# A change to a kernel

A Trainium2 kernel in raw Bass. Each change is traced through the code before it is run; then its result is given, and at the end why.

## The inputs

From the reference program:

~~~python
kernel_name = 'mk_xattn_ffn_d1_seqx_r2_876ec2'
~~~

The reference program's inputs, by name, type and shape:

~~~text
x: float32 [4, 1024, 512]
ctx_1024: float32 [4, 2048, 512]
mask_BxS_bf1: bool [4, 1024]
L0_xattn_W_q: float32 [512, 512]
L0_xattn_W_k: float32 [512, 512]
L0_xattn_W_v: float32 [512, 512]
L0_xattn_W_o: float32 [512, 512]
L0_ffn_rhs: float32 [512, 512]
~~~

## The kernel

This version passes the check below. Parts that the changes do not touch are left out, as marked.

~~~python
import math
from contextlib import ExitStack
import concourse.bass as bass
from concourse import mybir
F32, F32R, BF16, U8, I32 = mybir.dt.float32, mybir.dt.float32r, mybir.dt.bfloat16, mybir.dt.uint8, mybir.dt.int32
ALU, ACT, AX = mybir.AluOpType, mybir.ActivationFunctionType, mybir.AxisListType
B, SQ, SK, D, H = 4, 1024, 2048, 512, 16
DH = D // H
G = 4
P = 128
KC = D // P
QB = 512
KT = SK // P
STEPS = 2 * KT
LAG = 2
RING = 4
CTX_HALF = 256
ROWS = 256
EPS = 1e-5
ROUND = 1.5 * 2 ** 23
CLIP = 50.0
SAFE_NORMS = 0.96 * CLIP * CLIP * DH
CREDIT = 1
THIRDS = 3
BOTH = {
# ... lines 26 to 33 left out
    24: [("N", 2, "q"), ("V", 1, 0, 0)], 25: [("whole", 1), ("V", 1, 0, 1)], 26: [("V", 1, 0, 2), ("bound",)],
    27: [("next_orows",), ("T", 1), ("V", 1, 1, 0)], 28: [("V", 1, 1, 1)], 29: [("V", 1, 1, 2), ("flag",)],
    30: [("F", 1), ("split", 2)],
}
ALONE = {
    0: [("load_raw", 1), ("load_x", 1), ("K", 0, 0)], 1: [("load_raw", 2), ("K", 0, 1)],
    2: [("K", 0, 2), ("stats", 0)], 3: [("K", 0, 3), ("apply", 0)], 4: [("X", 0), ("stats", 1), ("V", 0, 0, 0)],
    5: [("N", 0, "k"), ("apply", 1), ("X", 1)], 6: [("load_x", 2), ("Q", 0)], 7: [("Q", 1)], 8: [("Q", 2)], 9: [("Q", 3)],
    10: [("split", 1), ("V", 0, 1, 0)], 11: [("N", 2, "q")],
    12: [("K", 1, 0)], 13: [("K", 1, 1)], 14: [("K", 1, 2)], 15: [("K", 1, 3)],
    16: [("split", 2), ("V", 1, 0, 0)], 17: [("N", 1, "k"), ("bound",), ("V", 1, 1, 0), ("flag",)],
}
for at, done in tuple(ALONE.items()):
    ALONE[at] = [q for p in done for q in ([p[:-1] + (third,) for third in range(THIRDS)] if p[0] == "V" else [p])]
PIECES = "KVXQOTFN"
SOON = "KQN"
STAGE_C = ("O", "T", "F", "next_orows", "load_xr", "quant", "whole")
DIRECT = (4, 8)
class Segment:
    def __init__(self, a, b, c, prev, more, batches, parts, direct=(), last_a=False):
        self.a, self.b, self.c = a, b, c
        self.prev = prev
        self.last_a = last_a
        self.more = more
        self.batches, self.parts = batches, parts
        self.n = (batches[1] - batches[0]) * (parts[1] - parts[0])
        self.plan = BOTH if b else ALONE
        assert all(kt < KT - RING for kt in direct)
        self.direct = direct
        self.added = [kt for kt in range(KT) if kt not in direct]
        self.adds = len(self.added) - 1
    def at(self, slot):
        return [p for p in self.plan.get(slot, []) if (self.c if p[0] in STAGE_C else self.a)]
    def pieces(self, slot):
        return [p for p in self.at(slot) if p[0] in PIECES]
    def tiles(self):
        out = []
        for slot in range(STEPS):
            for p in self.pieces(slot):
                if p[0] not in "VO" or p[-1] == 0:
                    out.append(p[:-1] if p[0] in "VO" else p)
        return out
    def nth(self, *tile):
        return self.tiles().index(tile) + 1
    def adds_to(self, kt):
        return max(self.added.index(kt), 1) if kt in self.added else None
SEGMENTS = [
# ... lines 81 to 89 left out
    Segment(0, 0, 0, 1, 0, (4, 5), (0, 1)),
]
FIRST_B, FIRST_C = (min(s for s, g in enumerate(SEGMENTS) if on(g)) for on in (lambda g: g.b, lambda g: g.c))
for before, segment in zip(SEGMENTS, SEGMENTS[1:]):
    segment.direct_before = before.direct
    assert segment.n == 1 or not segment.prev or segment.direct == before.direct
COUNTS = {
    "x_loaded": (32, 0, 0), "raw_loaded": (32, 0, 0), "orows_loaded": (0, 0, 32), "xr_loaded": (0, 0, 32),
    "k_loaded0": (0, 64, 0), "k_loaded1": (0, 64, 0), "k_loaded2": (0, 64, 0), "k_loaded3": (0, 64, 0),
    "v_loaded0": (0, 16, 0), "v_loaded1": (0, 16, 0), "v_loaded2": (0, 16, 0), "v_loaded3": (0, 16, 0),
    "q_loaded0": (0, 64, 0), "q_loaded1": (0, 64, 0),
    "hi_stored0": (96, 0, 0), "hi_stored1": (96, 0, 0), "lo_stored0": (96, 0, 0), "lo_stored1": (96, 0, 0),
    "v_stored": (64, 0, 0), "o_stored": (0, 64, 0), "y_stored": (0, 0, 32),
    "bound_gathered": (16, 0, 0),
    "denoms_spread": (0, 32, 0), "recips_stored": (0, 32, 0), "recips_loaded": (0, 32, 0),
    "scores_full": (0, 64, 0), "step_summed": (0, 32, 0), "acc_summed": (0, 2, 0),
    "tile_full": (21, 0, 6),
    "squared": (12, 0, 0),
    "exp_done": (0, 64, 0), "ctx_hi_done": (2, 0, 0), "hi_done": (14, 0, 0), "v_copied": (4, 0, 0), "qT_copied": (0, 0, 2),
    "denoms_copied": (0, 2, 0), "sums_copied": (0, 2, 0),
    "norms_read": (3, 0, 0), "bound_ready": (1, 0, 0), "flag_ready": (1, 0, 0),
    "probs_ready": (0, 64, 0), "add_done": (0, None, 0), "ctx_split": (2, 0, 0), "lo_done": (14, 0, 0), "recips_ready": (0, 2, 0),
    "dve_chain": (7, 0, 14), "var_ready": (2, 0, 2), "xn_ready": (2, 0, 0),
    "x1_done": (0, 0, 2), "rounded": (0, 0, 2), "q8_ready": (0, 0, 2), "y_scaled": (0, 0, 2),
    "rstd_ready": (2, 0, 2), "y_added": (0, 0, 2),
    "attn_normed": (0, 4, 0), "attn_split": (0, 2, 0),
}
class Counter:
    def __init__(self, sems, s, it):
        self.sems, self.it, self.s = sems, it, s
        self.seg = SEGMENTS[s] if s < len(SEGMENTS) else None
    def per(self, name, seg):
        a, b, c = COUNTS[name]
        if name == "add_done":
            b = 4 * seg.adds
        return a * seg.a + b * seg.b + c * seg.c
    def wait_alone(self, eng, name, k):
        self.wait(eng, name, k)
        eng.sem_inc(self.sems["waits_alone"], 1)
    def wait(self, eng, name, k):
        base = CREDIT + sum(self.per(name, g) * g.n for g in SEGMENTS[:self.s]) + k
        if self.seg is None or self.seg.n == 1:
            if base >= 1:
                eng.wait_ge(self.sems[name], base)
            return
        per = self.per(name, self.seg)
        assert base >= 1, (name, k, self.s)
        eng.wait_ge(self.sems[name], self.it * per + base if per else base)
def program(nc, x, ctxT, mask, wqT, wkT, wvT, woT, rhsT, out):
    es = ExitStack()
    with es:
        def sb(name, shape, dt=F32):
            return es.enter_context(nc.sbuf_tensor(name, shape, dt))
        def pb(name, shape, dt=F32):
            return es.enter_context(nc.psum_tensor(name, shape, dt))
        def sem(name):
            return es.enter_context(nc.semaphore(name))
        k_parts = nc.dram_tensor("k_parts", (B * G, 2, P, SK), F32).ap()
        q_parts = nc.dram_tensor("q_parts", (B * G, 2, P, SQ), F32).ap()
        v_parts = nc.dram_tensor("v_parts", (B * G, P, KT, P), F32).ap()
        o_parts = nc.dram_tensor("o_parts", (B * G, 2, P, SQ), F32).ap()
        recip_row = nc.dram_tensor("recip_row", (G, QB), F32).ap()
# ... lines 152 to 163 left out
        q_stack = sb("q_stack", [P, 2, G, QB], F32R)
        v_sb = sb("v_sb", [P, KT, P])
        probs = sb("probs", [P, RING, G, QB])
        acc = sb("acc", [P, G, QB])
        raw = sb("raw", [P, KC, CTX_HALF])
        ctx_hi = sb("ctx_hi", [P, KC, CTX_HALF], F32R)
        ctx_lo = sb("ctx_lo", [P, KC, CTX_HALF], F32R)
        stage_hi = sb("stage_hi", [P, 2, ROWS], F32R)
        stage_lo = sb("stage_lo", [P, 2, ROWS], F32R)
        v_stage = sb("v_stage", [P, D])
        row_hi = sb("row_hi", [P, KC, ROWS], F32R)
        row_lo = sb("row_lo", [P, KC, ROWS], F32R)
        x_in = sb("x_in", [P, D])
# ... lines 177 to 180 left out
        stats = sb("stats", [P, 6])
# ... lines 182 to 195 left out
        head_sum = sb("head_sum", [P, G, H], BF16)
# ... lines 197 to 201 left out
        rhs_raw = acc
        rhs_q8 = [(xr, normed)[c // 2][:, :].bitcast(BF16)[:, c % 2 * D:(c % 2 + 1) * D] for c in range(KC)]
        scale_diag = denoms
        ones_sq = sums[:, 0:P]
        split_alone = k_stack[:, :, :, :].rearrange("p a h t -> p a (h t)")[:, 0, :].rearrange("p (n k t) -> p n k t", n=2, k=KC)
        alone = v_sb[:, :, :].rearrange("p a b -> p (a b)")
        v_squares = v_stage[:, :].bitcast(BF16).rearrange("p (m t) -> p m t", m=KC)
        class Buffers:
            def __init__(self, seg, t):
                self.raw, self.hi, self.lo, self.x_in, self.squares = raw, ctx_hi, ctx_lo, x_in[:, :], v_squares
                if not seg.b:
                    self.squares = alone[:, 3 * D:4 * D].bitcast(BF16).rearrange("p (m t) -> p m t", m=KC)
                    if t == 1:
                        self.raw = alone[:, 0:KC * CTX_HALF].rearrange("p (k t) -> p k t", k=KC)
                        self.hi, self.lo = split_alone[:, 0], split_alone[:, 1]
                        self.x_in = alone[:, 2 * D:3 * D]
        scores = pb("scores", [P, 4, QB])
        wsum = pb("wsum", [P, QB])
# ... lines 220 to 222 left out
        sems = {n: sem(n) for n in names}
# ... lines 224 to 230 left out
        NCONST = 6
        def runs(eng, body, between):
            for s, seg in enumerate(SEGMENTS):
                if s in (FIRST_B, FIRST_C):
                    between(Counter(sems, s, 0))
                if seg.n == 1:
                    body(seg, Counter(sems, s, 0), 0)
                else:
                    with eng.Fori(0, seg.n) as it:
                        body(seg, Counter(sems, s, it), it)
        TAIL = SQ // P
# ... lines 242 to 254 left out
        def load_rows(sp, c):
            for part in range(2):
                sp.dma_start(t_rows[c % 2][part][:, :, :].bitcast(F32),
                             o_parts[(B - 1) * G:B * G, part, :, c * ROWS:(c + 1) * ROWS].rearrange("g p t -> p g t")) \
                    .then_inc(ts[f"rows_loaded{c}"], 16)
        def load_residuals(sp, ct, half):
            if half == 0:
                ct.wait_alone(sp, "step_summed", -LAG)
                ct.wait_alone(sp, "add_done", -1)
            sp.dma_start(t_x[:, half * 4:half * 4 + 4, :], x[first_tile + half * 4:first_tile + half * 4 + 4, :, :].rearrange("t p d -> p t d")) \
                .then_inc(ts[f"x_loaded{half}"], 16)
        def last_rows_sync(sp):
            t_start.wait_alone(sp, "o_stored", 0)
            for c in range(G // 2, G):
                sp.wait_ge(ts["o_full"], 2 * (c - 1))
                load_rows(sp, c)
            for t in range(TAIL):
                sp.wait_ge(ts["y_added"], t + 1)
                sp.dma_start(out[first_tile + t, :, :], t_n[:, t, :]).then_inc(ts["y_stored"], 16)
            sp.wait_ge(ts["y_stored"], 16 * TAIL)
            t_start.wait_alone(sp, "y_stored", 0)
        def last_rows_tensor(pe, three_passes):
            t_start.wait(pe, "exp_done", 0)
            def project(t):
                if t % 2 == 0:
                    pe.wait_ge(ts[f"rows_loaded{t // 2}"], 32)
                if t >= 4:
                    pe.wait_ge(ts["x1_done"], t - 3)
                hi, lo = t_rows[t // 2 % 2]
                rows = slice(t % 2 * P, (t % 2 + 1) * P)
                three_passes(scores[:, t % 4, :], (lambda kc: hi[:, kc, rows], lambda kc: lo[:, kc, rows]),
                             (lambda kc: w_hi["o"][:, kc, :], lambda kc: w_lo["o"][:, kc, :]), None).then_inc(ts["o_full"], 1)
            def transpose(t):
                pe.wait_ge(ts["q8_ready"], t + 1)
                if t >= 2:
                    pe.wait_ge(ts["qT_copied"], t - 1)
                for kc in range(KC):
                    last = nc.tensor.transpose(tile[:, t % 2, 0:QB // 2].bitcast(BF16)[:, kc * P:(kc + 1) * P],
                                               t_q8[:, t, kc * P:(kc + 1) * P], ident_bf[:, :])
                last.then_inc(ts["t_full"], 1)
            def feed_forward(t):
                pe.wait_ge(ts["qT_copied"], t + 1)
                if t >= 2:
                    pe.wait_ge(ts["y_scaled"], t - 1)
                elif t == 0:
                    t_start.wait(pe, "sums_copied", 0)
                for kc in range(KC):
                    last = nc.tensor.matmul((wsum, dsum)[t % 2][:, :], t_qT[:, t, kc, :], rhs_q[:, kc, :],
                                            start=(kc == 0), stop=(kc == KC - 1))
                last.then_inc(ts["f_full"], 1)
# ... lines 305 to 311 left out
            def apply(t):
                act.wait_ge(ts["shifted"], t + 1)
                nc.scalar.activation(t_n[:, t, :], t_x[:, t, :], ACT.Identity, bias=t_var[:, t:t + 1], scale=t_rstd[:, t:t + 1]) \
                    .then_inc(ts["applied"], 1)
            def whole(t):
                act.wait_ge(ts["rounded"], t + 1)
                nc.scalar.activation(t_q8[:, t, :], t_n[:, t, :], ACT.Copy, bias=-ROUND).then_inc(ts["q8_ready"], 1)
            def copy(t):
                act.wait_ge(ts["t_full"], t + 1)
                nc.scalar.copy(t_qT[:, t, :, :], tile[:, t % 2, 0:QB // 2].bitcast(BF16).rearrange("p (k t) -> p k t", k=KC)) \
                    .then_inc(ts["qT_copied"], 1)
# ... lines 323 to 328 left out
            def link(ins):
                nonlocal chain
                chain += 1
                ins.then_inc(ts["chain"], 1)
                dve.wait_ge(ts["chain"], chain)
            def residual(t):
                dve.wait_ge(ts[f"x_loaded{t // 4}"], 16)
                dve.wait_ge(ts["o_full"], t + 1)
                nc.vector.scalar_tensor_tensor(t_x[:, t, :], scores[:, t % 4, :], mask_f[:, first_tile + t:first_tile + t + 1],
                                               t_x[:, t, :], ALU.mult, ALU.add).then_inc(ts["x1_done"], 1)
                dve.wait_ge(ts["x1_done"], t + 1)
                link(nc.vector.bn_stats(t_stats[:, t, :], t_x[:, t, :]))
                link(nc.vector.bn_aggr(t_mean_var[:, t, :], t_stats[:, t, :]))
                nc.vector.tensor_scalar(t_var[:, t:t + 1], t_mean_var[:, t, 1:2], EPS, None, ALU.add).then_inc(ts["var_ready"], 1)
            def shift(t):
                dve.wait_ge(ts["rstd_ready"], t + 1)
                nc.vector.tensor_scalar(t_var[:, t:t + 1], t_rstd[:, t:t + 1], t_mean_var[:, t, 0:1], -1.0, ALU.mult, ALU.mult) \
                    .then_inc(ts["shifted"], 1)
            def quantise(t):
                dve.wait_ge(ts["applied"], t + 1)
                link(nc.vector.tensor_reduce(t_amax[:, t:t + 1], t_n[:, t, :], AX.X, ALU.max, apply_absolute_value=True))
                link(nc.vector.tensor_scalar(t_scale[:, t:t + 1], t_amax[:, t:t + 1], 1e-12, 1.0 / 127.0, ALU.max, ALU.mult))
                link(nc.vector.reciprocal(t_inv[:, t:t + 1], t_scale[:, t:t + 1]))
                nc.vector.tensor_scalar(t_n[:, t, :], t_n[:, t, :], t_inv[:, t:t + 1], ROUND, ALU.mult, ALU.add).then_inc(ts["rounded"], 1)
            def scale(t):
                dve.wait_ge(ts["f_full"], t + 1)
                nc.vector.scalar_tensor_tensor(t_n[:, t, :], (wsum, dsum)[t % 2][:, :], t_scale[:, t:t + 1], rhs_scale[:, :],
                                               ALU.mult, ALU.mult).then_inc(ts["y_scaled"], 1)
# ... lines 357 to 365 left out
            def power(t):
                pool.wait_ge(ts["var_ready"], t + 1)
                nc.gpsimd.tensor_tensor(t_rstd[:, t:t + 1], t_var[:, t:t + 1], minus_half[:, :], ALU.pow).then_inc(ts["rstd_ready"], 1)
            def add(t):
                pool.wait_ge(ts["y_scaled"], t + 1)
                nc.gpsimd.tensor_tensor(t_n[:, t, :], t_n[:, t, :], t_x[:, t, :], ALU.add).then_inc(ts["y_added"], 1)
# ... lines 372 to 379 left out
        def _(sp):
# ... lines 381 to 386 left out
            def load_last():
                sp.dma_start(rhs_raw[:, :, :], rhsT).then_inc(rhs_loaded, 16)
                sp.dma_start(mask_u8[:, :], mask).then_inc(mask_loaded, 16)
            def load_k(c, j, quarter):
                src = k_parts[bass.ds(j, 1), :, :, quarter * 4 * P:(quarter + 1) * 4 * P]
                for part in range(2):
                    for twice in range(2):
                        at = 64 * twice + 32 * part
                        sp.dma_start(k_stack[at:at + DH, quarter, :, :].bitcast(F32),
                                     src[:, part].rearrange("o (h d) t -> d (o h) t", d=DH)).then_inc(sems[f"k_loaded{quarter}"], 16)
            def load_v(j, quarter):
                sp.dma_start(v_sb[:, 4 * quarter:4 * quarter + 4, :],
                             v_parts[bass.ds(j, 1), :, 4 * quarter:4 * quarter + 4, :].rearrange("o p t n -> p (o t) n")) \
                    .then_inc(sems[f"v_loaded{quarter}"], 16)
            def load_q(j, qb):
                src = q_parts[bass.ds(j, 1), :, :, qb * QB:(qb + 1) * QB]
                for r in range(4):
                    sp.dma_start(q_stack[DH * r:DH * r + DH, qb, :, :].bitcast(F32),
                                 src[:, r // 2].rearrange("o (h d) t -> d (o h) t", d=DH)).then_inc(sems[f"q_loaded{qb}"], 16)
            def load_raw(dst, rows, half):
                sp.dma_start(dst, ctxT[bass.ds(rows, 1), :, :, half * CTX_HALF:(half + 1) * CTX_HALF].rearrange("o p k t -> p (o k) t")) \
                    .then_inc(sems["raw_loaded"], 16)
            def load_orows(b, c):
                for part, dst in ((0, row_hi), (1, row_lo)):
                    sp.dma_start(dst[:, :, :].bitcast(F32),
                                 o_parts[bass.ds((b - 1) * G, G), part, :, bass.ds(c * ROWS, ROWS)].rearrange("g p t -> p g t")) \
                        .then_inc(sems["orows_loaded"], 16)
            def iteration(seg, ct, b, c):
                j = b * G + c
                seen_hi = seen = stage = 0
                n_tile = {"V": 0}
                for slot in range(STEPS):
                    for p in seg.at(slot):
                        kind, t = p[0], p[-1]
                        if kind == "load_raw" and not (t == 2 and seg.last_a):
                            ct.wait_alone(sp, "ctx_split", t if seg.b else t - 1)
                            load_raw(Buffers(seg, t).raw[:, :, :], j + G + t // 2, t % 2)
                        elif kind == "next_orows":
# ... lines 425 to 437 left out
                            sp.dma_start(safe_row[:, :], safe[:, :]).then_inc(sems["bound_gathered"], 16)
                        elif kind == "load_x" and not (t == 2 and seg.last_a):
                            ct.wait_alone(sp, "tile_full", seg.nth("X", t - 1) if seg.b else 0 if t == 1 else seg.nth("X", 0))
                            sp.dma_start(Buffers(seg, t).x_in, x[bass.ds((j + G) * 2 + t, 1), :, :].rearrange("o p d -> p (o d)")) \
                                .then_inc(sems["x_loaded"], 16)
                    if slot == 0 and seg.b:
                        for n in ("hi_stored0", "hi_stored1", "lo_stored0", "lo_stored1", "v_stored"):
                            ct.wait_alone(sp, n, 0)
                        ct.wait_alone(sp, "scores_full", 0)
                        load_k(ct, j, 3)
                        load_q(j, 1)
                    if slot == 2 and seg.b:
                        ct.wait_alone(sp, "step_summed", 0)
# ... lines 451 to 462 left out
                    for first, k, on in ((0, 0, seg.prev), (KT, 1, seg.b)):
# ... lines 464 to 470 left out
                        if slot == first + 5:
                            ct.wait_alone(sp, "recips_ready", k)
                            sp.dma_start(recip_row.rearrange("h (a j) -> (h a) j", j=G * QB // P), recip_c[:, :]).then_inc(sems["recips_stored"], 16)
                        if slot == first + 6:
# ... lines 475 to 483 left out
                                    .then_inc(sems["o_stored"], 16)
                    for p in seg.pieces(slot):
                        kind = p[0]
                        if kind in "KQX":
                            seen_hi += 1
                        if kind in "KQ":
                            s = stage % 2
                            if kind == "K":
                                m, dst, width, at = p[2], k_parts, CTX_HALF, c * 2 * CTX_HALF + p[1] * CTX_HALF
                            else:
                                m, dst, width, at = p[1], q_parts, ROWS, c * ROWS
                            for part, ready, src, n in ((0, "hi_done", stage_hi, f"hi_stored{s}"), (1, "lo_done", stage_lo, f"lo_stored{s}")):
                                ct.wait_alone(sp, ready, seen_hi)
                                sp.dma_start(dst[bass.ds((b + 1) * G + m, 1), part, :, bass.ds(at, width)].rearrange("o p t -> (o p) t"),
                                             src[:, s, :].bitcast(F32)).then_inc(sems[n], 16)
                            stage += 1
                        if kind == "V" and p[3] == THIRDS - 1:
                            n_tile["V"] += 1
                            ct.wait_alone(sp, "v_copied", n_tile["V"])
                            sp.dma_start(v_parts[bass.ds((b + 1) * G, G), :, bass.ds(c * 4 + p[1] * 2 + p[2], 1), :].rearrange("g p o n -> p g (o n)"),
                                         v_stage[:, :].rearrange("p (g n) -> p g n", g=G)).then_inc(sems["v_stored"], 16)
                        if kind == "F":
                            ct.wait_alone(sp, "y_added", p[1] + 1)
                            sp.dma_start(out[bass.ds((j - G) * 2 + p[1], 1), :, :].rearrange("o p d -> p (o d)"), normed[:, :]) \
                                .then_inc(sems["y_stored"], 16)
            for s, seg in enumerate(SEGMENTS):
                if s == 0:
                    load_last()
                if s == len(SEGMENTS) - 1:
                    load_residuals(sp, Counter(sems, s, 0), 0)
                if s == FIRST_B:
                    first = Counter(sems, s, 0)
                    for n in ("hi_stored0", "hi_stored1", "lo_stored0", "lo_stored1", "v_stored"):
                        first.wait_alone(sp, n, 0)
                    for quarter in range(3):
                        load_k(first, 0, quarter)
                        if quarter == 0:
                            load_q(0, 0)
                        load_v(0, quarter)
# ... lines 523 to 539 left out
        def _(pe):
            pe.wait_ge(const_made, NCONST)
            pe.wait_ge(w_done, 3)
            def three_passes(dst, stat, mov, third):
                (sh, sl), (mh, ml) = stat, mov
                todo = [(kc, s, m) for kc in range(KC) for s, m in ((sh, mh), (sl, mh), (sh, ml))]
                size = len(todo) // THIRDS
                lo, hi = (0, len(todo)) if third is None else (third * size, (third + 1) * size)
                for n in range(lo, hi):
                    kc, s, m = todo[n]
                    last = nc.tensor.matmul(dst, s(kc), m(kc), start=(n == 0), stop=(n == len(todo) - 1))
                return last
            def body(seg, ct, it):
# ... lines 553 to 576 left out
                def scores_of(n):
                    qb, kt = divmod(n, KT)
                    if kt == 0:
                        ct.wait(pe, f"q_loaded{qb}", 64)
                    if qb == 0 and kt % 4 == 0:
                        ct.wait(pe, f"k_loaded{kt // 4}", 64)
                    for pair in range(2):
                        ct.wait(pe, "exp_done", 2 * n + pair - 1)
                        for h in (2 * pair, 2 * pair + 1):
                            last = nc.tensor.matmul(scores[:, h, :], k_stack[:, kt // 4, h, (kt % 4) * P:(kt % 4 + 1) * P],
                                                    q_stack[:, qb, h, :], start=True, stop=True)
                        last.then_inc(sems["scores_full"], 1)
# ... lines 589 to 609 left out
                for slot in range(STEPS):
                    if seg.b:
                        scores_of(slot)
                    for p in seg.pieces(slot):
# ... lines 614 to 626 left out
                        if kind == "K":
                            _, hf, m = p
                            ct.wait(pe, "ctx_split", hf + 1)
                            cols = slice(m * P, (m + 1) * P)
                            last = three_passes(tile[:, bank, 0:CTX_HALF],
                                                (lambda kc: w_hi["k"][:, kc, cols], lambda kc: w_lo["k"][:, kc, cols]),
                                                (lambda kc: ctx.hi[:, kc, :], lambda kc: ctx.lo[:, kc, :]), third)
                        elif kind == "V":
                            _, hf, t_, _h = p
                            ct.wait(pe, "ctx_split", hf + 1)
                            rows = slice(t_ * P, (t_ + 1) * P)
                            last = three_passes(tile[:, bank, :],
# ... lines 639 to 644 left out
                        elif kind == "Q":
                            m = p[1]
                            ct.wait(pe, "lo_done", lo_x1[0])
                            cols = slice(m * P, (m + 1) * P)
                            last = three_passes(tile[:, bank, 0:ROWS],
# ... lines 650 to 660 left out
                                last = nc.tensor.transpose(tile[:, bank, 0:QB // 2].bitcast(BF16)[:, kc * P:(kc + 1) * P],
                                                           q8[:, kc * P:(kc + 1) * P], ident_bf[:, :])
                        elif kind == "N":
                            sq += KC
                            ct.wait(pe, "squared", sq)
                            for m in range(KC):
                                last = nc.tensor.matmul(tile[0:H, bank, 0:ROWS], head_sum[:, m, :], ctx.squares[:, m, :],
                                                        start=(m == 0), stop=(m == KC - 1))
                        else:
                            ct.wait(pe, "qT_copied", p[1] + 1)
                            for kc in range(KC):
                                last = nc.tensor.matmul(tile[:, bank, :], qT[:, kc, :], rhs_q[:, kc, :],
                                                        start=(kc == 0), stop=(kc == KC - 1))
                        if full:
                            last.then_inc(sems["tile_full"], 1)
                    if seg.prev and slot < LAG or seg.b and slot >= LAG:
                        sums_of(slot - LAG)
            def between(ct):
                if ct.s == FIRST_B:
                    pe.wait_ge(diag_ready, KC)
                    for c in range(KC):
                        last = nc.tensor.matmul(scores[:, 0, c * P:(c + 1) * P], ones_sq, scale_diag[:, c * P:(c + 1) * P],
                                                start=True, stop=True)
                    last.then_inc(scale_full, 1)
                    pe.wait_ge(scale_copied, 1)
                    return
                for n in ("v_copied", "lo_done", "norms_read"):
                    ct.wait(pe, n, 0)
                for c in range(KC):
# ... lines 690 to 692 left out
                    for kc in range(KC):
                        last = nc.tensor.transpose(tile[:, c % 2, 0:QB // 2].bitcast(BF16)[:, kc * P:(kc + 1) * P],
                                                   rhs_q8[c][:, kc * P:(kc + 1) * P], ident_bf[:, :])
                    last.then_inc(rhs_tiles, 1)
                pe.wait_ge(rhs_copied, KC)
                pe.wait_ge(w_done, 4)
# ... lines 699 to 701 left out
        def _(act):
            def weight_hi(i, w):
                act.wait_ge(w_loaded[w], 16)
                nc.scalar.copy(w_hi[w][:, :, :], probs[:, i, :, :]).then_inc(w_hi_done, 1)
            start = Counter(sems, 0, 0)
            weight_hi(0, "k")
            start.wait(act, "raw_loaded", 16)
            nc.scalar.copy(ctx_hi[:, :, :], raw[:, :, :]).then_inc(sems["ctx_hi_done"], 1)
            weight_hi(1, "v")
            weight_hi(2, "q")
            def between(ct):
                if ct.s == FIRST_B:
                    weight_hi(3, "o")
                    act.wait_ge(scale_full, 1)
                    nc.scalar.copy(rhs_scale[:, :], scores[:, 0, :]).then_inc(scale_copied, 1)
                    return
                for c in range(KC):
                    act.wait_ge(rhs_tiles, c + 1)
                    nc.scalar.copy(rhs_q[:, :, c * P:(c + 1) * P],
                                   tile[:, c % 2, 0:QB // 2].bitcast(BF16).rearrange("p (k n) -> p k n", k=KC)).then_inc(rhs_copied, 1)
            def body(seg, ct, it):
                full = hi = v = t = stage = 0
                for slot in range(STEPS):
                    if seg.b:
                        kt = slot % KT
                        for pair in range(2):
                            ct.wait(act, "scores_full", 2 * slot + pair + 1)
                            if pair == 0 and (seg.prev or slot >= RING):
                                old = slot - RING
                                ct.wait(act, "step_summed", old + 1)
                                oq, ok = divmod(old % STEPS, KT)
                                if ok in seg.added:
                                    ct.wait(act, "add_done", 2 * (seg.adds * (2 * (old // STEPS) + oq) + seg.adds_to(ok)))
                            nc.scalar.activation(probs[:, slot % RING, 2 * pair:2 * pair + 2, :], scores[:, 2 * pair:2 * pair + 2, :],
                                                 ACT.Exp, scale=1.0 / math.sqrt(DH)).then_inc(sems["exp_done"], 1)
                    for p in seg.at(slot):
                        kind = p[0]
                        if kind == "split" and not (p[1] == 2 and seg.last_a):
                            hf = p[1]
                            ct.wait(act, "raw_loaded", 16 * (hf + 1))
                            if seg.b:
                                ct.wait(act, "tile_full", seg.nth("V", hf - 1, 1))
                            else:
                                ct.wait(act, "tile_full", seg.nth("V", 0, 1) if hf == 2 else 0)
                            buffers = Buffers(seg, hf)
                            nc.scalar.copy(buffers.hi[:, :, :], buffers.raw[:, :, :]).then_inc(sems["ctx_hi_done"], 1)
                        if kind == "whole":
                            ct.wait(act, "rounded", p[1] + 1)
                            nc.scalar.activation(q8[:, :], normed[:, :], ACT.Copy, bias=-ROUND).then_inc(sems["q8_ready"], 1)
                        if kind not in PIECES or kind in "VO" and p[-1] < THIRDS - 1:
                            continue
                        full += 1
                        bank = (full - 1) % 2
                        if kind in "KXQVT":
                            ct.wait(act, "tile_full", full)
                        if kind in "KQ":
                            s, u = stage % 2, stage // 2
                            ct.wait(act, f"hi_stored{s}", 16 * u)
                            ct.wait(act, "lo_done", max(hi - 1, 0))
                            nc.scalar.copy(stage_hi[:, s, :], tile[:, bank, 0:ROWS]).then_inc(sems["hi_done"], 1)
                            if seg.b:
                                ct.wait(act, "v_stored", 16 * v)
                            ct.wait(act, "hi_done", hi + 1)
                            nc.scalar.activation(Buffers(seg, 0).squares[:, p[-1], :], stage_hi[:, s, :].bitcast(F32), ACT.Square).then_inc(sems["squared"], 1)
                            stage += 1
                            hi += 1
                        elif kind == "X":
                            ct.wait(act, "tile_full", seg.nth("O", p[1]) if seg.c else 0)
                            nc.scalar.copy(row_hi[:, :, p[1] * P:(p[1] + 1) * P],
                                           tile[:, bank, :].rearrange("p (k t) -> p k t", k=KC)).then_inc(sems["hi_done"], 1)
                            hi += 1
                        elif kind == "V":
                            ct.wait(act, "v_stored", 16 * v)
                            nc.scalar.copy(v_stage[:, :], tile[:, bank, :]).then_inc(sems["v_copied"], 1)
                            v += 1
                        elif kind == "T":
                            nc.scalar.copy(qT[:, :, :], tile[:, bank, 0:QB // 2].bitcast(BF16).rearrange("p (k t) -> p k t", k=KC)) \
                                .then_inc(sems["qT_copied"], 1)
                    for first, k, on in ((0, 0, seg.prev), (KT, 1, seg.b)):
                        if on and slot == first + 1:
                            ct.wait(act, "acc_summed", k)
                            ct.wait(act, "attn_normed", 2 * (k - 1))
                            nc.scalar.copy(denoms[:, :], dsum[:, :]).then_inc(sems["denoms_copied"], 1)
                            ct.wait(act, "o_stored", 32 * (k - 1))
                            nc.scalar.copy(sums[:, :], wsum[:, :]).then_inc(sems["sums_copied"], 1)
            runs(act, body, between)
            last_rows_scalar(act)
        @block.vector
        def _(dve):
            chain = [0]
            def link(ins):
                chain[0] += 1
                ins.then_inc(rhs_chain, 1)
                dve.wait_ge(rhs_chain, chain[0])
# ... lines 796 to 803 left out
            def weight_lo(i, w):
                dve.wait_ge(w_hi_done, i + 1)
                nc.vector.tensor_tensor(w_lo[w][:, :, :], probs[:, i, :, :], w_hi[w][:, :, :].bitcast(F32), ALU.subtract).then_inc(w_done, 1)
            start = Counter(sems, 0, 0)
            weight_lo(0, "k")
            start.wait(dve, "ctx_hi_done", 1)
            nc.vector.tensor_tensor(ctx_lo[:, :, :], raw[:, :, :], ctx_hi[:, :, :].bitcast(F32), ALU.subtract).then_inc(sems["ctx_split"], 1)
# ... lines 811 to 830 left out
            def iteration(seg, ct, it, clip):
                links = adds = lo = stage = var = 0
                i_c = it + sum(g.n for g in SEGMENTS[:ct.s] if g.c)
                def link2(ins):
                    nonlocal links
                    links += 1
                    ins.then_inc(sems["dve_chain"], 1)
                    ct.wait(dve, "dve_chain", links)
                def layer_stats(src, u):
                    nonlocal var
                    link2(nc.vector.bn_stats(stats[:, :], src))
                    dve.sem_inc(sems["waits_alone"], 1)
                    link2(nc.vector.bn_aggr(mean_var[:, u, :], stats[:, :]))
                    ct.wait(dve, "rstd_ready", var)
                    nc.vector.tensor_scalar(var_eps[:, u:u + 1], mean_var[:, u, 1:2], EPS, None, ALU.add).then_inc(sems["var_ready"], 1)
                    var += 1
                lo_exp, hi_exp = math.exp(-CLIP), math.exp(CLIP)
                def row_work(p):
# ... lines 849 to 851 left out
                    if kind == "split" and not (t == 2 and seg.last_a):
                        ct.wait(dve, "ctx_hi_done", t + 1)
                        nc.vector.tensor_tensor(own.lo[:, :, :], own.raw[:, :, :], own.hi[:, :, :].bitcast(F32), ALU.subtract) \
                            .then_inc(sems["ctx_split"], 1)
                    elif kind == "stats":
                        ct.wait(dve, "x_loaded", 16 * (t + 1))
# ... lines 858 to 876 left out
                            .then_inc(sems["rounded"], 1)
                    if kind not in PIECES or kind in "VO" and p[-1] < THIRDS - 1:
                        return
                    full = seg.nth(*(p[:-1] if kind in "VO" else p))
                    bank = (full - 1) % 2
                    if kind in "KQ":
                        s, u = stage % 2, stage // 2
                        ct.wait(dve, "hi_done", lo + 1)
                        ct.wait(dve, f"lo_stored{s}", 16 * u)
                        nc.vector.tensor_tensor(stage_lo[:, s, :], tile[:, bank, 0:ROWS], stage_hi[:, s, :].bitcast(F32), ALU.subtract) \
                            .then_inc(sems["lo_done"], 1)
                        stage += 1
                        lo += 1
                    elif kind == "X":
                        ct.wait(dve, "hi_done", lo + 1)
                        cols = slice(t * P, (t + 1) * P)
                        nc.vector.tensor_tensor(row_lo[:, :, cols], tile[:, bank, :].rearrange("p (k t) -> p k t", k=KC),
                                                row_hi[:, :, cols].bitcast(F32), ALU.subtract).then_inc(sems["lo_done"], 1)
                        lo += 1
                    elif kind == "O":
# ... lines 897 to 903 left out
                    elif kind == "N":
                        ct.wait(dve, "tile_full", full)
                        nc.vector.tensor_reduce(norm[:, :], tile[0:H, bank, 0:ROWS], AX.X, ALU.max).then_inc(sems["norms_read"], 1)
                        ct.wait(dve, "norms_read", t + 1 if seg.b else (1, 3, 2)[t])
                        col = slice(0, 1) if p[2] == "k" else slice(1, 2)
# ... lines 909 to 913 left out
                for slot in range(STEPS):
# ... lines 915 to 918 left out
                    if seg.b:
                        qb, kt = divmod(slot, KT)
                        for pair in range(2):
# ... lines 922 to 924 left out
                            if clip:
                                nc.vector.tensor_scalar(now, now, hi_exp, lo_exp, ALU.min, ALU.max).then_inc(sems["probs_ready"], 1)
                                ct.wait(dve, "probs_ready", 2 * slot + pair + 1)
                            else:
                                dve.sem_inc(sems["probs_ready"], 1)
# ... lines 930 to 940 left out
                                nc.vector.tensor_tensor(acc[:, heads, :], other, now, ALU.add).then_inc(sems["add_done"], 1)
# ... lines 942 to 945 left out
                            nc.vector.reciprocal(recip_c[:, :], den_c[:, :]).then_inc(sems["recips_ready"], 1)
# ... lines 947 to 951 left out
            def body(seg, ct, it):
                if not seg.b:
                    iteration(seg, ct, it, False)
                    return
                ct.wait_alone(dve, "flag_ready", 0)
                is_safe = dve.value_load(all_safe[0:1, 0:1], min_val=0, max_val=1)
                with dve.If(is_safe == 0):
                    iteration(seg, ct, it, True)
                with dve.Else():
                    iteration(seg, ct, it, False)
# ... lines 962 to 972 left out
            def normalise(ct, k):
                ct.wait(pool, "recips_loaded", 16 * k)
                ct.wait(pool, "sums_copied", k)
                nc.gpsimd.tensor_tensor(o_hi[:, :], sums[:, :], denoms[:, :], ALU.mult).then_inc(sems["attn_normed"], 1)
                nc.gpsimd.tensor_tensor(sums[:, :], sums[:, :], denoms[:, :], ALU.mult).then_inc(sems["attn_normed"], 1)
                ct.wait(pool, "attn_normed", 2 * k)
                nc.gpsimd.tensor_tensor(sums[:, :], sums[:, :], o_hi[:, :].bitcast(F32), ALU.subtract).then_inc(sems["attn_split"], 1)
            def body(seg, ct, it):
                var = 0
                def power(u):
                    nonlocal var
                    var += 1
                    ct.wait(pool, "var_ready", var)
                    nc.gpsimd.tensor_tensor(rstd[:, u:u + 1], var_eps[:, u:u + 1], minus_half[:, :], ALU.pow).then_inc(sems["rstd_ready"], 1)
# ... lines 987 to 998 left out
def kernel(**inputs):
# ... lines 1000 to 1002 left out
    def chunks(w):
        return np.ascontiguousarray(w.reshape(KC, P, D).transpose(1, 0, 2))
    ctx = np.asarray(inputs["ctx_1024"])
# ... lines 1006 to 1014 left out
    args = {n: nc.dram_tensor(n, a.shape, mybir.dt.from_np(a.dtype), kind="ExternalInput").ap() for n, a in arrays.items()}
    y = nc.dram_tensor("y", (B * SQ // P, P, D), F32, kind="ExternalOutput").ap()
# ... lines 1017 to 1020 left out
~~~

## The check

Each version is built for the chip and then run in the instruction-level simulator with its race detector on. The run must end, and the outputs must be finite and agree with the reference within bounds. A version can fail by a data race, a semaphore race, a deadlock, NaN or inf, wrong values, a read of memory that it has not written, or a refusal by the build. The simulator fills memory that was never written with NaN and refuses most reads of bytes that still belong to an earlier tile. The race detector takes semaphore waits and drains, with what follows from them, as order. Queue order serves between TensorE's matmuls and transposes, except in the row-tile case below; on another engine it does not order a compute instruction's write after an earlier compute instruction's read, whatever the distance. It also counts as data races, when nothing orders them, two engines on one PSUM bank and 32-partition quadrant, reads included; two matmuls from different row tiles of one tiling mode into one bank and quadrant; and two Pool instructions in which different Q7 cores both read or both write the same 16 partitions, the cores being counted from each operand's start partition. A wait on an engine's compute instruction covers its earlier compute instructions. Most reads of SBUF or PSUM bytes last written under another tensor's name are refused, padding included.

## Change 1, to the kernel above

~~~diff
--- before.py
+++ after.py
@@ -37,18 +37,18 @@
 }
 ALONE = {
     0: [("load_raw", 1), ("load_x", 1), ("K", 0, 0)], 1: [("load_raw", 2), ("K", 0, 1)],
-    2: [("K", 0, 2), ("stats", 0)], 3: [("K", 0, 3), ("apply", 0)], 4: [("X", 0), ("stats", 1), ("V", 0, 0, 0)],
-    5: [("N", 0, "k"), ("apply", 1), ("X", 1)], 6: [("load_x", 2), ("Q", 0)], 7: [("Q", 1)], 8: [("Q", 2)], 9: [("Q", 3)],
-    10: [("split", 1), ("V", 0, 1, 0)], 11: [("N", 2, "q")],
-    12: [("K", 1, 0)], 13: [("K", 1, 1)], 14: [("K", 1, 2)], 15: [("K", 1, 3)],
-    16: [("split", 2), ("V", 1, 0, 0)], 17: [("N", 1, "k"), ("bound",), ("V", 1, 1, 0), ("flag",)],
+    2: [("K", 0, 2), ("stats", 0)], 3: [("K", 0, 3), ("apply", 0)],
+    4: [("X", 0), ("stats", 1), ("apply", 1), ("V", 0, 0, 0)], 5: [("X", 1), ("N", 0, "k"), ("split", 1), ("V", 0, 1, 0)],
+    6: [("load_x", 2), ("Q", 0)], 7: [("Q", 1)], 8: [("Q", 2)], 9: [("Q", 3)],
+    10: [("K", 1, 0)], 11: [("N", 2, "q"), ("K", 1, 1)], 12: [("K", 1, 2)], 13: [("K", 1, 3)],
+    14: [("split", 2), ("V", 1, 0, 0)], 15: [("N", 1, "k"), ("bound",), ("V", 1, 1, 0), ("flag",)],
 }
 for at, done in tuple(ALONE.items()):
     ALONE[at] = [q for p in done for q in ([p[:-1] + (third,) for third in range(THIRDS)] if p[0] == "V" else [p])]
 PIECES = "KVXQOTFN"
 SOON = "KQN"
 STAGE_C = ("O", "T", "F", "next_orows", "load_xr", "quant", "whole")
-DIRECT = (4, 8)
+DIRECT = (3, 8)
 class Segment:
     def __init__(self, a, b, c, prev, more, batches, parts, direct=(), last_a=False):
         self.a, self.b, self.c = a, b, c
@@ -93,12 +93,14 @@
 for before, segment in zip(SEGMENTS, SEGMENTS[1:]):
     segment.direct_before = before.direct
     assert segment.n == 1 or not segment.prev or segment.direct == before.direct
+STAGED = 12
 COUNTS = {
     "x_loaded": (32, 0, 0), "raw_loaded": (32, 0, 0), "orows_loaded": (0, 0, 32), "xr_loaded": (0, 0, 32),
     "k_loaded0": (0, 64, 0), "k_loaded1": (0, 64, 0), "k_loaded2": (0, 64, 0), "k_loaded3": (0, 64, 0),
     "v_loaded0": (0, 16, 0), "v_loaded1": (0, 16, 0), "v_loaded2": (0, 16, 0), "v_loaded3": (0, 16, 0),
     "q_loaded0": (0, 64, 0), "q_loaded1": (0, 64, 0),
-    "hi_stored0": (96, 0, 0), "hi_stored1": (96, 0, 0), "lo_stored0": (96, 0, 0), "lo_stored1": (96, 0, 0),
+    **{f"{part}_stored{n}": (lambda seg, n=n: 0 if not seg.a else 16 * STAGED // 4 if not seg.b else 16 * STAGED // 2 if n < 2 else 0)
+       for part in ("hi", "lo") for n in range(4)},
     "v_stored": (64, 0, 0), "o_stored": (0, 64, 0), "y_stored": (0, 0, 32),
     "bound_gathered": (16, 0, 0),
     "denoms_spread": (0, 32, 0), "recips_stored": (0, 32, 0), "recips_loaded": (0, 32, 0),
@@ -108,7 +110,7 @@
     "exp_done": (0, 64, 0), "ctx_hi_done": (2, 0, 0), "hi_done": (14, 0, 0), "v_copied": (4, 0, 0), "qT_copied": (0, 0, 2),
     "denoms_copied": (0, 2, 0), "sums_copied": (0, 2, 0),
     "norms_read": (3, 0, 0), "bound_ready": (1, 0, 0), "flag_ready": (1, 0, 0),
-    "probs_ready": (0, 64, 0), "add_done": (0, None, 0), "ctx_split": (2, 0, 0), "lo_done": (14, 0, 0), "recips_ready": (0, 2, 0),
+    "probs_ready": (0, 64, 0), "add_done": lambda seg: 4 * seg.adds * seg.b, "ctx_split": (2, 0, 0), "lo_done": (14, 0, 0), "recips_ready": (0, 2, 0),
     "dve_chain": (7, 0, 14), "var_ready": (2, 0, 2), "xn_ready": (2, 0, 0),
     "x1_done": (0, 0, 2), "rounded": (0, 0, 2), "q8_ready": (0, 0, 2), "y_scaled": (0, 0, 2),
     "rstd_ready": (2, 0, 2), "y_added": (0, 0, 2),
@@ -119,9 +121,9 @@
         self.sems, self.it, self.s = sems, it, s
         self.seg = SEGMENTS[s] if s < len(SEGMENTS) else None
     def per(self, name, seg):
+        if callable(COUNTS[name]):
+            return COUNTS[name](seg)
         a, b, c = COUNTS[name]
-        if name == "add_done":
-            b = 4 * seg.adds
         return a * seg.a + b * seg.b + c * seg.c
     def wait_alone(self, eng, name, k):
         self.wait(eng, name, k)
@@ -205,12 +207,17 @@
         ones_sq = sums[:, 0:P]
         split_alone = k_stack[:, :, :, :].rearrange("p a h t -> p a (h t)")[:, 0, :].rearrange("p (n k t) -> p n k t", n=2, k=KC)
         alone = v_sb[:, :, :].rearrange("p a b -> p (a b)")
-        v_squares = v_stage[:, :].bitcast(BF16).rearrange("p (m t) -> p m t", m=KC)
+        stages_alone = q_stack[:, 1, :, :].rearrange("p h t -> p (h t)").rearrange("p (n s t) -> p n s t", n=2, s=4)
+        def stage_of(seg, n):
+            hi, lo, bufs = (stage_hi, stage_lo, 2) if seg.b else (stages_alone[:, 0], stages_alone[:, 1], 4)
+            return hi[:, n % bufs, :], lo[:, n % bufs, :], n % bufs, n // bufs
+        def squares_of(seg, n):
+            at = v_stage[:, :] if seg.b else alone[:, 3 * D:4 * D] if n == 0 else probs[:, 0, n, :]
+            return at.bitcast(BF16).rearrange("p (m t) -> p m t", m=KC)
         class Buffers:
             def __init__(self, seg, t):
-                self.raw, self.hi, self.lo, self.x_in, self.squares = raw, ctx_hi, ctx_lo, x_in[:, :], v_squares
+                self.raw, self.hi, self.lo, self.x_in = raw, ctx_hi, ctx_lo, x_in[:, :]
                 if not seg.b:
-                    self.squares = alone[:, 3 * D:4 * D].bitcast(BF16).rearrange("p (m t) -> p m t", m=KC)
                     if t == 1:
                         self.raw = alone[:, 0:KC * CTX_HALF].rearrange("p (k t) -> p k t", k=KC)
                         self.hi, self.lo = split_alone[:, 0], split_alone[:, 1]
@@ -441,7 +448,7 @@
                             sp.dma_start(Buffers(seg, t).x_in, x[bass.ds((j + G) * 2 + t, 1), :, :].rearrange("o p d -> p (o d)")) \
                                 .then_inc(sems["x_loaded"], 16)
                     if slot == 0 and seg.b:
-                        for n in ("hi_stored0", "hi_stored1", "lo_stored0", "lo_stored1", "v_stored"):
+                        for n in [f"{part}_stored{n}" for part in ("hi", "lo") for n in range(4)] + ["v_stored"]:
                             ct.wait_alone(sp, n, 0)
                         ct.wait_alone(sp, "scores_full", 0)
                         load_k(ct, j, 3)
@@ -487,15 +494,15 @@
                         if kind in "KQX":
                             seen_hi += 1
                         if kind in "KQ":
-                            s = stage % 2
                             if kind == "K":
                                 m, dst, width, at = p[2], k_parts, CTX_HALF, c * 2 * CTX_HALF + p[1] * CTX_HALF
                             else:
                                 m, dst, width, at = p[1], q_parts, ROWS, c * ROWS
-                            for part, ready, src, n in ((0, "hi_done", stage_hi, f"hi_stored{s}"), (1, "lo_done", stage_lo, f"lo_stored{s}")):
+                            hi, lo, s, _ = stage_of(seg, stage)
+                            for part, ready, src, n in ((0, "hi_done", hi, f"hi_stored{s}"), (1, "lo_done", lo, f"lo_stored{s}")):
                                 ct.wait_alone(sp, ready, seen_hi)
                                 sp.dma_start(dst[bass.ds((b + 1) * G + m, 1), part, :, bass.ds(at, width)].rearrange("o p t -> (o p) t"),
-                                             src[:, s, :].bitcast(F32)).then_inc(sems[n], 16)
+                                             src.bitcast(F32)).then_inc(sems[n], 16)
                             stage += 1
                         if kind == "V" and p[3] == THIRDS - 1:
                             n_tile["V"] += 1
@@ -513,7 +520,7 @@
                     load_residuals(sp, Counter(sems, s, 0), 0)
                 if s == FIRST_B:
                     first = Counter(sems, s, 0)
-                    for n in ("hi_stored0", "hi_stored1", "lo_stored0", "lo_stored1", "v_stored"):
+                    for n in [f"{part}_stored{n}" for part in ("hi", "lo") for n in range(4)] + ["v_stored"]:
                         first.wait_alone(sp, n, 0)
                     for quarter in range(3):
                         load_k(first, 0, quarter)
@@ -664,7 +671,7 @@
                             sq += KC
                             ct.wait(pe, "squared", sq)
                             for m in range(KC):
-                                last = nc.tensor.matmul(tile[0:H, bank, 0:ROWS], head_sum[:, m, :], ctx.squares[:, m, :],
+                                last = nc.tensor.matmul(tile[0:H, bank, 0:ROWS], head_sum[:, m, :], squares_of(seg, p[1])[:, m, :],
                                                         start=(m == 0), stop=(m == KC - 1))
                         else:
                             ct.wait(pe, "qT_copied", p[1] + 1)
@@ -755,14 +762,14 @@
                         if kind in "KXQVT":
                             ct.wait(act, "tile_full", full)
                         if kind in "KQ":
-                            s, u = stage % 2, stage // 2
-                            ct.wait(act, f"hi_stored{s}", 16 * u)
+                            to, _, s, before = stage_of(seg, stage)
+                            ct.wait(act, f"hi_stored{s}", 16 * before)
                             ct.wait(act, "lo_done", max(hi - 1, 0))
-                            nc.scalar.copy(stage_hi[:, s, :], tile[:, bank, 0:ROWS]).then_inc(sems["hi_done"], 1)
+                            nc.scalar.copy(to, tile[:, bank, 0:ROWS]).then_inc(sems["hi_done"], 1)
                             if seg.b:
                                 ct.wait(act, "v_stored", 16 * v)
                             ct.wait(act, "hi_done", hi + 1)
-                            nc.scalar.activation(Buffers(seg, 0).squares[:, p[-1], :], stage_hi[:, s, :].bitcast(F32), ACT.Square).then_inc(sems["squared"], 1)
+                            nc.scalar.activation(squares_of(seg, p[1] if kind == "K" else 2)[:, p[-1], :], to.bitcast(F32), ACT.Square).then_inc(sems["squared"], 1)
                             stage += 1
                             hi += 1
                         elif kind == "X":
@@ -880,10 +887,10 @@
                     full = seg.nth(*(p[:-1] if kind in "VO" else p))
                     bank = (full - 1) % 2
                     if kind in "KQ":
-                        s, u = stage % 2, stage // 2
+                        staged_hi, to, s, before = stage_of(seg, stage)
                         ct.wait(dve, "hi_done", lo + 1)
-                        ct.wait(dve, f"lo_stored{s}", 16 * u)
-                        nc.vector.tensor_tensor(stage_lo[:, s, :], tile[:, bank, 0:ROWS], stage_hi[:, s, :].bitcast(F32), ALU.subtract) \
+                        ct.wait(dve, f"lo_stored{s}", 16 * before)
+                        nc.vector.tensor_tensor(to, tile[:, bank, 0:ROWS], staged_hi.bitcast(F32), ALU.subtract) \
                             .then_inc(sems["lo_done"], 1)
                         stage += 1
                         lo += 1
~~~

### Trace

1. Hunks in order.
- ALONE: apply 1 moves to slot 4. Slot 5 becomes X1, N0, split 1, V01. K1 starts at 10, N2 is in 11, split 2 in 14, N1 and V11 in 15. DIRECT changes from (4, 8) to (3, 8).
- COUNTS: `hi_stored`/`lo_stored` grow from two to four names each, with callable counts; `add_done` becomes a lambda. `per` calls callables.
- Views: `stages_alone` on `q_stack[:, 1]`; `stage_of`; `squares_of` on `v_stage`, `alone[:, 3*D:4*D]` or `probs[:, 0, n, :]`. Buffers loses `squares`.
- SP: two waits over all eight names; store sources come from `stage_of`.
- PE: N reads `squares_of(seg, p[1])`.
- ACT and DVE: staging buffers, store waits and squares destinations.

2. Tile list of an alone iteration: K00..K03 = 1-4, X0 = 5, V00 = 6, X1 = 7, N0 = 8, V01 = 9, Q0..Q3 = 10-13, K10 = 14, N2 = 15, K11 = 16, K12 = 17, K13 = 18, V10 = 19, N1 = 20, V11 = 21. Total 21, equal to `"tile_full": (21, 0, 6)`. The first two and last three tiles keep their kinds, so the wrap between iterations has the same shape as before.

3. Does every bank reuse have a possible wait? Bank is (full-1)%2. X1 (bank 0) follows X0; N0 (bank 1) follows V00; V01 (bank 0) follows X1; Q0 (bank 1) follows N0; N2 (bank 0) follows Q3; K12 (bank 0) follows N2. PE's release waits lie in the partly omitted `body` and cannot be quoted. All kinds of predecessor have a counter (`lo_done`, `v_copied`, `norms_read`). On the reader side K/Q/X keep ACT before DVE through `hi_done`, so those two do not meet in a bank.

4. Could slot 5 block? DVE may take N0 before X1, depending on lines left out. N0 needs tile_full 8, which needs tile 6 copied and squares 4, neither needing DVE's X1 result. V01 needs tile 7 released, which comes after. Either order advances. X1 needs xn_ready 2; apply 1 stands in slot 4 after stats 1, and its input load sits in slot 0, waiting only on `tile_full` 0. In-place normalisation of t=1 uses `alone[:, 2*D:3*D]`, not X0's `x_in`. No cycle shows.

5. Norm indices: `(1, 3, 2)[t]` with order N0, N2, N1 gives norms_read 1, 2, 3. PE's `sq` gives squared 4, 8, 12; squares are issued K0 (4), Q (8), K1 (12). N2 in slot 11 comes after K10's square, so 9 may be present, but 8 already covers all Q squares. Correct.

6. Is K10's square written where N2 reads? K1 goes to `probs[:, 0, 1, :]`, Q to `probs[:, 0, 2, :]`, K0 to `alone[:, 3*D:4*D]`. N passes p[1] = 0, 2, 1, matching the writer's `p[1] if kind == "K" else 2`. Each is 512 fp32 = 1024 bf16 = 4 × 256. Next-iteration writes wait on `tile_full` of a tile after the corresponding N on PE, so the read is covered.

7. Who else owns probs slot 0? Prologue: `weight_hi(0, "k")` and `weight_lo(0, "k")` read it. PE starts only after `pe.wait_ge(w_done, 3)`, and ACT's first such square waits on tile_full; DVE's read waited on `w_hi_done`, covering ACT's read. Weight "o" stays in slot 3. At the first b segment, ACT's Exp waits on `scores_full`, issued by PE after N1 and N2, covering their reads. Closed.

8. Split timing. Split 1 on ACT waits raw_loaded 32 and tile_full 0, meaning all previous-iteration tiles, so `split_alone` has no live K1/V1 reader. DVE follows `ctx_hi_done`. Split 2 waits `seg.nth("V", 0, 1)` = 9; half 0 readers are tiles 1-4, 6, 9, all at or before it. K10 waits ctx_split 2. load_raw 1 waits ctx_split 0: iteration it needs 1+2·it, and the previous split 1 supplies exactly that after credit and prologue. Holds.

9. Staging sizes: q_stack[:, 1] is 4·512 = 2048 = 2·4·256. Stages 0-11 use buffers n%4, `before` 0, 1, 2. Per semaphore 3 stores × 16 = 48 = 16*12//4. For b segments 96 on n<2, 0 otherwise; with a=0 the result is 0. Stage 4 waits hi_stored0 at 16, stage 8 at 32, after base. One store per semaphore is in flight, because the next copy waits on the earlier store.

10. Does an ACT rewrite race with ACT's own Square read four stages earlier? `ct.wait(act, "hi_done", hi + 1)` before a later Square waits on a later ACT copy, which covers the earlier Square. DVE's read of staged hi is older than `lo_done` hi-1. DVE's rewrite of lo waits `lo_stored{s}`. Closed.

11. Handover of q_stack: `load_q(0, 0)` touches only index 0. `load_q(j, 1)` comes after waits on all eight store names and v_stored. The last Square (stage 11) precedes ACT's V11 copy, whose v_copied gates the v_stored DMA, so it too is covered. DVE's last read is covered by lo_done before the lo store. The same waits cover v_sb and k_stack. In b segments names 2 and 3 have per = 0, and `if per else base` gives a constant already reached.

12. Are the four new semaphores created and credited? `names` is built in lines left out; the dictionary reads `{n: sem(n) for n in names}`. Its source is not shown. The names visible are fewer than the 256 on the core, of which some are reserved.

13. DIRECT (3, 8): the assertion needs kt < 12, true. added = 0, 1, 2, 4...; adds = 13 as before; adds_to(4) = 3, adds_to(2) = 2, so add_done waits shift consistently. The first add, kt 0 with 1, is still inside the ring. Step 3's probs are held by `step_summed` alone; the direct sum on PE is in `sums_of`, left out. PE reaches kt 3 at slot 5 of a block, and dsum is copied at slot first+1, before `sums_copied`. The margin shrinks by one slot, with the ordering wait not printed.

14. Operand legality: the F32R views keep their dtype and shape [P, 256]; ACT writes SBUF bf16 squares; PE reads SBUF. Locals `before`, `to`, `staged_hi` shadow no counter, and SP's `hi, lo` are not counters there. `add_done` gives 4·adds for b and 0 otherwise.

15. No fault found. The riskiest new access is the DMA into q_stack[:, 1] over the alone staging area; the loop of `ct.wait_alone(sp, n, 0)` over the eight names and v_stored closes it. Residual doubt rests in PE's unseen bank and dsum waits. The forecast is a pass.

Verdict before the run: it passes the check (chance of passing: 85 in 100).

### Result

The version passed the check.

## Why change 1 passed

A near version failed with a semaphore race:

~~~text
SemaphoreRace: Activation (I-9488) waits for semaphore $114 hi_stored0 >= 49, which can be met by SP (I-261) (incremented it to 49) and also by SP (I-293) (incremented it to 65): on hardware the wait may pass after either.
~~~

From that version to this one (the hunks that bear on the fault; 5 others are left out):

~~~diff
--- before.py
+++ after.py
@@ -99,5 +100,6 @@
     "v_loaded0": (0, 16, 0), "v_loaded1": (0, 16, 0), "v_loaded2": (0, 16, 0), "v_loaded3": (0, 16, 0),
     "q_loaded0": (0, 64, 0), "q_loaded1": (0, 64, 0),
-    "hi_stored0": (96, 0, 0), "hi_stored1": (96, 0, 0), "lo_stored0": (96, 0, 0), "lo_stored1": (96, 0, 0),
+    **{f"{part}_stored{n}": (lambda seg, n=n: 0 if not seg.a else 16 * STAGED // 4 if not seg.b else 16 * STAGED // 2 if n < 2 else 0)
+       for part in ("hi", "lo") for n in range(4)},
     "v_stored": (64, 0, 0), "o_stored": (0, 64, 0), "y_stored": (0, 0, 32),
     "bound_gathered": (16, 0, 0),
@@ -209,5 +211,5 @@
         def stage_of(seg, n):
             hi, lo, bufs = (stage_hi, stage_lo, 2) if seg.b else (stages_alone[:, 0], stages_alone[:, 1], 4)
-            return hi[:, n % bufs, :], lo[:, n % bufs, :], max(n // 2 - bufs // 2 + 1, 0)
+            return hi[:, n % bufs, :], lo[:, n % bufs, :], n % bufs, n // bufs
         def squares_of(seg, n):
             at = v_stage[:, :] if seg.b else alone[:, 3 * D:4 * D] if n == 0 else probs[:, 0, n, :]
@@ -493,10 +495,9 @@
                             seen_hi += 1
                         if kind in "KQ":
-                            s = stage % 2
                             if kind == "K":
                                 m, dst, width, at = p[2], k_parts, CTX_HALF, c * 2 * CTX_HALF + p[1] * CTX_HALF
                             else:
                                 m, dst, width, at = p[1], q_parts, ROWS, c * ROWS
-                            hi, lo, _ = stage_of(seg, stage)
+                            hi, lo, s, _ = stage_of(seg, stage)
                             for part, ready, src, n in ((0, "hi_done", hi, f"hi_stored{s}"), (1, "lo_done", lo, f"lo_stored{s}")):
                                 ct.wait_alone(sp, ready, seen_hi)
@@ -762,6 +763,6 @@
                             ct.wait(act, "tile_full", full)
                         if kind in "KQ":
-                            to, _, stored = stage_of(seg, stage)
-                            ct.wait(act, f"hi_stored{stage % 2}", 16 * stored)
+                            to, _, s, before = stage_of(seg, stage)
+                            ct.wait(act, f"hi_stored{s}", 16 * before)
                             ct.wait(act, "lo_done", max(hi - 1, 0))
                             nc.scalar.copy(to, tile[:, bank, 0:ROWS]).then_inc(sems["hi_done"], 1)
@@ -887,7 +888,7 @@
                     bank = (full - 1) % 2
                     if kind in "KQ":
-                        staged_hi, to, stored = stage_of(seg, stage)
+                        staged_hi, to, s, before = stage_of(seg, stage)
                         ct.wait(dve, "hi_done", lo + 1)
-                        ct.wait(dve, f"lo_stored{stage % 2}", 16 * stored)
+                        ct.wait(dve, f"lo_stored{s}", 16 * before)
                         nc.vector.tensor_tensor(to, tile[:, bank, 0:ROWS], staged_hi.bitcast(F32), ALU.subtract) \
                             .then_inc(sems["lo_done"], 1)
~~~

The easiest place to break was the wait before a staging buffer is reused. An alone iteration stages 12 tiles through four buffers. `n % bufs` names the semaphore and `n // bufs` counts the earlier stores on it. Stage 8 reuses buffer 0 and waits for `hi_stored0` at CREDIT 1 + 32 = 33. Only stage 4's store brings it there. Stage 4's copy had itself waited for stage 0's store, and stage 8's own store follows stage 8's copy. So one store per semaphore is outstanding.

The near version kept four buffers but two semaphores, chosen by `stage % 2`, with a target of `n // 2 - bufs // 2 + 1` stores. For stage 8 that is 3, hence 1 + 48 = 49, the value in the message. Stage 4's store nominally reaches 49 and stage 6's reaches 65. Both can be in flight, since stage 6 uses another buffer and does not wait for stage 4's store. The mapping of the two SP ids to these stages is likely.

The deciding rule comes from the message. The Trainium skill's page on DMA agrees: two DMAs in flight on one semaphore can pass early a wait that counts only the first, so it asks for one semaphore per in-flight slot. The counts, 48 per name alone and 96 on two names with b, match the stores.

On a chip. No chip run of this version is shown, and a pass in the simulator leaves that open.

The trace in hindsight. The forecast was right. Step 9 decided it: one store in flight per semaphore, with 16 and 32 above base at stages 4 and 8, recounted and correct. Step 3 rested on unprinted PE release waits, step 4 partly on unprinted DVE work, step 12 on the unprinted `names`, and step 13 on unprinted `sums_of`. The pass settles for the checker that the four new semaphores exist and that neither the tile banks nor the earlier direct sum conflict; what orders them remains unprinted.

To carry over. When a staging ring fed to DMA stores grows, check that the completion semaphores grow with it and each wait target counts only stores of that slot, or that each store a wait does not count is ordered after the wait or after the stores it counts, and that per-segment totals and handover waits cover every new name.
